# A change to a kernel

A Trainium2 kernel in Tile for eight cores. Each change is traced through the code before it is run; then its result is given, and at the end why.

## The inputs

From the reference program:

~~~python
kernel_name = 'mk_flamingo_gated_d1_seqx_r8_3b777a'
~~~

The reference program's inputs, by name, type and shape, before any split over the cores:

~~~text
x: bfloat16 [4, 256, 128]
ctx_2048: bfloat16 [4, 256, 256]
mask_BxS2_fk1: bfloat16 [4, 256]
g_xattn: bfloat16 [1]
g_ffn: bfloat16 [1]
L0_xattn_W_src: bfloat16 [256, 256]
L0_xattn_b_src: bfloat16 [256]
L0_xattn_W_tgt: bfloat16 [128, 128]
L0_xattn_b_tgt: bfloat16 [128]
L0_xattn_W_out: bfloat16 [128, 256]
L0_xattn_b_out: bfloat16 [128]
L0_ffn_router_w: bfloat16 [128, 8]
L0_ffn_router_b: bfloat16 [8]
L0_ffn_w1: bfloat16 [8, 128, 1024]
L0_ffn_b1: bfloat16 [8, 1024]
L0_ffn_w2: bfloat16 [8, 512, 128]
L0_ffn_b2: bfloat16 [8, 128]
~~~

## The kernel

This version passes the check below.

~~~python
from concourse import bass, mybir
BF = mybir.dt.bfloat16
F32 = mybir.dt.float32
I32 = mybir.dt.int32
I16 = mybir.dt.int16
U32 = mybir.dt.uint32
ALU = mybir.AluOpType
ACT = mybir.ActivationFunctionType
AX = mybir.AxisListType
def input_shard_spec():
    b = ("core_a", "core_b")
    return {
        "x": (b, "hbm", None),
        "ctx_2048": (b, None, None),
        "mask_BxS2_fk1": (b, None),
    }
def kernel(tc, ins, outs):
    nc = tc.nc
    out = outs[0]
    x, ctx, mask = ins["x"], ins["ctx_2048"], ins["mask_BxS2_fk1"]
    g_x, g_f = ins["g_xattn"], ins["g_ffn"]
    W_src, b_src = ins["L0_xattn_W_src"], ins["L0_xattn_b_src"]
    W_tgt, b_tgt = ins["L0_xattn_W_tgt"], ins["L0_xattn_b_tgt"]
    W_out, b_out = ins["L0_xattn_W_out"], ins["L0_xattn_b_out"]
    r_w, r_b = ins["L0_ffn_router_w"], ins["L0_ffn_router_b"]
    w1, b1 = ins["L0_ffn_w1"], ins["L0_ffn_b1"]
    w2, b2 = ins["L0_ffn_w2"], ins["L0_ffn_b2"]
    P = 128
    CAP = 48
    V, S, G, T = nc.vector, nc.scalar, nc.gpsimd, nc.tensor
    with tc.sbuf_pool(name="sb", bufs=1) as sb, tc.psum_pool(name="ps", bufs=1) as psp, tc.psum_pool(name="psw", bufs=1) as pswp, tc.manual_schedule():
        def bank(k, dt=F32):
            n = 512 if dt == F32 else 1024
            return psp.tile([P, n], dt, name=f"bank{k}", tag=f"bank{k}")
        def st(shape, dt, name):
            return sb.tile(shape, dt, name=name)
        def mm(out, lhsT, rhs, start, stop):
            T.matmul(out, lhsT=lhsT, rhs=rhs, start=start, stop=stop, skip_group_check=True)
        x_sb = st([P, P], BF, "x_sb")
        ctx_sb = st([P, 2, 256], BF, "ctx_sb")
        wsrc_sb = st([P, 2, 256], BF, "wsrc_sb")
        wtgt_sb = st([P, P], BF, "wtgt_sb")
        wout_sb = st([P, 256], BF, "wout_sb")
        mbc = st([P, 256], BF, "mbc")
        tmbc = st([P, P], BF, "tmbc")
        gg = st([P, 2], BF, "gg")
        bsrc = st([P, 256], BF, "bsrc")
        btgt = st([P, P], BF, "btgt")
        bout = st([P, P], BF, "bout")
        rb = st([P, 8], BF, "rb")
        rw = st([P, 8], BF, "rw")
        b1_sb = st([P, 1024], BF, "b1_sb")
        b2_sb = st([P, P], BF, "b2_sb")
        w1_sb = st([P, 8, 1024], BF, "w1_sb")
        w2_sb = st([P, 4, 8, P], BF, "w2_sb")
        ones = st([P, 512], BF, "ones")
        mones = st([P, P], BF, "mones")
        rones = st([P, P], BF, "rones")
        c32 = st([P, 256], BF, "c32")
        ident = st([P, P], BF, "ident")
        ident2 = st([P, P, 2], BF, "ident2")
        sel = st([P, 3, 8, CAP], BF, "sel")
        blk = st([P, 8, 64], BF, "blk")
        tri = st([P, P], BF, "tri")
        pow2 = st([P, 8], BF, "pow2")
        pinv = st([P, 8], BF, "pinv")
        D = st([P, 8, 64], BF, "D")
        aT = st([P, 4, 8, 64], BF, "aT")
        pm = st([P, 2], F32, "pm")
        pmi = st([P, 2], I32, "pmi")
        iota8 = st([P, 8], F32, "iota8")
        epst = st([P, 1], F32, "epst")
        mone1 = st([P, 2], F32, "mone1")
        vaug = st([P, 2, 8, 17], BF, "vaug")
        nc.scalar.preload_act_table_set("natural_log_exp_and_others")
        V.memset(ones[:], 1.0)
        V.memset(btgt[:], 0.0)
        V.memset(bsrc[:], 0.0)
        V.memset(bout[:], 0.0)
        V.memset(b1_sb[:], 0.0)
        V.memset(b2_sb[:], 0.0)
        nc.sync.dma_start(out=x_sb[:], in_=x[0, :, :])
        nc.scalar.dma_start(out=ctx_sb[:], in_=ctx[0, :, :].rearrange("(c p) f -> p c f", p=P))
        nc.sync.dma_start(out=wsrc_sb[:], in_=W_src[:, :].rearrange("(c p) f -> p c f", p=P))
        nc.scalar.dma_start(out=wtgt_sb[:], in_=W_tgt[:, :])
        pid = nc.sync.partition_id()
        nc.scalar.dma_start(out=wout_sb[:], in_=W_out[:, :])
        nc.scalar.dma_start(out=gg[:, 0:1], in_=g_x[:].partition_broadcast(P))
        nc.scalar.dma_start(out=gg[:, 1:2], in_=g_f[:].partition_broadcast(P))
        nc.sync.dma_start(out=tmbc[:], in_=mask[0, bass.ds((pid % 2) * P, P)].partition_broadcast(P))
        nc.sync.dma_start(out=b1_sb[0:8, :], in_=b1[:, :])
        nc.sync.dma_start(out=b2_sb[0:8, :], in_=b2[:, :])
        for e in range(0, 8, 2):
            nc.sync.dma_start(out=w1_sb[:, e : e + 2, :], in_=w1[e : e + 2, :, :].rearrange("e d f -> d e f"))
        for c in range(4):
            nc.sync.dma_start(out=w2_sb[:, c, :, :], in_=w2[:, c * P : (c + 1) * P, :].rearrange("e p d -> p e d"))
        G.memset(ident[:], 1.0)
        G.affine_select(out=ident[:], in_=ident[:], pattern=[[-1, P]], compare_op=ALU.is_equal, fill=0.0, base=0, channel_multiplier=1)
        G.iota(pmi[:], pattern=[[0, 2]], base=0, channel_multiplier=1)
        G.dma_start(out=mbc[:], in_=mask[0, :].partition_broadcast(P))
        G.dma_start(out=btgt[0:1, :], in_=b_tgt[:].unsqueeze(0))
        G.dma_start(out=bsrc[0:1, :], in_=b_src[:].unsqueeze(0))
        G.dma_start(out=bout[0:1, :], in_=b_out[:].unsqueeze(0))
        G.dma_start(out=rw[:], in_=r_w[:, :])
        G.dma_start(out=rb[:], in_=r_b[:].partition_broadcast(P))
        G.tensor_copy(ident2[:], ident[:].unsqueeze(2).to_broadcast([P, P, 2]))
        V.memset(epst[:], 1e-5)
        V.memset(mone1[:], -1.0)
        V.memset(mones[:], -1.0)
        V.memset(rones[:], 1.0 / P)
        V.memset(c32[:], 1.0 / 32.0)
        V.memset(vaug[:, :, :, 16:17], 1.0)
        V.tensor_scalar(out=pmi[:], in0=pmi[:], scalar1=16, scalar2=None, op0=ALU.bitwise_and)
        V.tensor_scalar(out=pm[:, 1:2], in0=pmi[:, 1:2], scalar1=1.0 / 64.0, scalar2=None, op0=ALU.mult)
        V.tensor_scalar(out=pm[:, 0:1], in0=pm[:, 1:2], scalar1=-1.0, scalar2=0.25, op0=ALU.mult, op1=ALU.add)
        warm = pswp.tile([P, 512], F32, name="warm")
        def fill(k, n=256):
            for _ in range(k):
                mm(warm[:, 0:n], ones[:, 0:P], ones[:, 0:n], True, True)
        def rstd_of(mv, nm):
            ln = st([P, 1], F32, nm + "_ln")
            rs = st([P, 1], F32, nm + "_rs")
            S.activation(ln[:], mv[:, 1:2], ACT.Ln, bias=epst[:])
            S.activation(rs[:], ln[:], ACT.Exp, scale=-0.5)
            return rs
        ctxT = st([P, 2, 256], BF, "ctxT")
        wkT = st([P, 2, P], BF, "wkT")
        wvT = st([P, 2, P], BF, "wvT")
        wqT = st([P, P], BF, "wqT")
        woT = st([P, 2, P], BF, "woT")
        xnT = st([P, P], BF, "xnT")
        mb = st([P, 256], BF, "mb")
        tmx = st([P, 2, P], BF, "tmx")
        kT = st([P, 256], BF, "kT")
        qx = st([P, 2, P], BF, "qx")
        xn = st([P, P], BF, "xn")
        bs1 = st([P, 6], F32, "bs1")
        mv1 = st([P, 2], F32, "mv1")
        fill(5, 512)
        V.bn_stats(bs1[:], x_sb[:])
        V.bn_aggr(mv1[:], bs1[:])
        rs1 = rstd_of(mv1, "ln1")
        V.tensor_scalar(out=xn[:], in0=x_sb[:], scalar1=mv1[:, 0:1], scalar2=rs1[:], op0=ALU.subtract, op1=ALU.mult)
        def flip(k, dst_engine, dst, blocks):
            pt = bank(k, BF)
            n = len(blocks) * P
            for i, blk in enumerate(blocks):
                T.transpose(pt[:, i * P : (i + 1) * P], blk, ident[:])
            return lambda: dst_engine(dst, pt[:, 0:n])
        e0 = flip(0, S.copy, ctxT[:, 0, :], [ctx_sb[:, c, 0:P] for c in range(2)])
        e1 = flip(1, V.tensor_copy, ctxT[:, 1, :], [ctx_sb[:, c, P : 2 * P] for c in range(2)])
        e0()
        e2 = flip(2, S.copy, wkT[:].rearrange("p a b -> p (a b)"), [wsrc_sb[:, 0, fc * P : (fc + 1) * P] for fc in range(2)])
        pkq = bank(6)
        pk, pq = pkq[:, 0:256], pkq[:, 256 : 256 + P]
        mm(pq, btgt[:], ones[:, 0:P], True, False)
        mm(pk, bsrc[:, 0:P], ones[:, 0:256], False, False)
        e3 = flip(3, V.tensor_copy, xnT[:], [xn[:]])
        e4 = flip(4, V.tensor_copy, wqT[:], [wtgt_sb[:]])
        e1()
        e2()
        V.tensor_scalar(out=mb[:], in0=mbc[:], scalar1=0.0, scalar2=-1e30, op0=ALU.is_equal, op1=ALU.mult)
        e3()
        e4()
        for fc in range(2):
            mm(pk, wkT[:, fc, :], ctxT[:, fc, :], False, fc == 1)
        mm(pq, wqT[:], xnT[:], False, True)
        e5 = flip(5, S.copy, wvT[:].rearrange("p a b -> p (a b)"), [wsrc_sb[:, 1, fc * P : (fc + 1) * P] for fc in range(2)])
        e5()
        for i in range(2):
            V.tensor_scalar(out=tmx[:, i, :], in0=tmbc[:], scalar1=pm[:, i : i + 1], scalar2=None, op0=ALU.mult)
        V.tensor_tensor(out=kT[:], in0=pk, in1=mbc[:], op=ALU.mult)
        V.tensor_tensor(out=qx[:], in0=pq.unsqueeze(1).to_broadcast([P, 2, P]), in1=tmx[:], op=ALU.mult)
        eg = st([P, 2], F32, "eg")
        tg = st([P, 2], F32, "tg")
        tgh = st([P, 1], F32, "tgh")
        G.tensor_scalar(out=eg[:], in0=gg[:], scalar1=40.0, scalar2=2.0, op0=ALU.min, op1=ALU.mult)
        S.activation(eg[:], eg[:], ACT.Exp)
        G.tensor_scalar(out=eg[:], in0=eg[:], scalar1=1.0, scalar2=None, op0=ALU.add)
        G.tensor_tensor(out=tg[:], in0=eg[:], in1=mone1[:], op=ALU.pow)
        G.tensor_scalar(out=tg[:], in0=tg[:], scalar1=-2.0, scalar2=1.0, op0=ALU.mult, op1=ALU.add)
        wo_raw = st([P, 256], BF, "wo_raw")
        e6 = flip(0, S.copy, wo_raw[:], [wout_sb[:, fc * P : (fc + 1) * P] for fc in range(2)])
        e6()
        mx = st([P, 8], BF, "mx")
        R = st([P, 4, P, 2], BF, "R")
        at = st([P, 4, 2, 2, P], BF, "at")
        qd = [slice(32 * j, 32 * j + 32) for j in range(4)]
        v1s = [None] * 4
        v2s = [None] * 4
        for j in range(4):
            v1s[j] = bank(1 + j)[:].rearrange("p (i s) -> p i s", i=2)
            mm(v1s[j], c32[qd[j], 0:P], mb[qd[j], :].unsqueeze(1).to_broadcast([32, 2, 256]), True, False)
        fill(2)
        for i in range(2):
            for j in range(4):
                mm(v1s[j][:, i, :], qx[qd[j], i, :], kT[qd[j], :], False, True)
        rwc = st([P, 8], F32, "rwc")
        def scoreT(js):
            for j in js:
                v2s[j] = bank((6, 0, 1, 2)[j])[:].rearrange("p (c n) -> p c n", c=2)
            for c in range(2):
                for j in js:
                    mm(v2s[j][:, c, :], mb[qd[j], c * P : (c + 1) * P], c32[qd[j], :], c == 0, False)
            for c in range(2):
                for j in js:
                    mm(v2s[j][:, c, :], kT[qd[j], c * P : (c + 1) * P], qx[qd[j], :, :].rearrange("p i t -> p (i t)"), False, False)
        for j in range(4):
            V.tensor_reduce(out=mx[:, 2 * j : 2 * j + 2], in_=v1s[j], axis=AX.X, op=ALU.max)
            (V if j == 3 else G).tensor_tensor(
                out=R[:, j, :, :], in0=ident2[:], in1=mx[:, 2 * j : 2 * j + 2].unsqueeze(1).to_broadcast([P, P, 2]), op=ALU.mult
            )
        scoreT(range(2))
        pv = bank(5)
        for c in range(2):
            mm(pv[:, c * P : (c + 1) * P], ones[:, 0:P], bsrc[:, P:256], c == 0, False)
        for c in range(2):
            mm(pv[:, 256 + c : 257 + c], mbc[:, c * P : (c + 1) * P], rones[:, 0:1], False, True)
        for c in range(2):
            for fc in range(2):
                mm(pv[:, c * P : (c + 1) * P], ctxT[:, fc, c * P : (c + 1) * P], wvT[:, fc, :], False, fc == 1)
        mm(pv[:, 258:266], rones[:], rw[:], False, True)
        fill(2)
        V.tensor_tensor(out=rwc[:], in0=rw[:], in1=pv[:, 258:266], op=ALU.subtract)
        mcol = st([P, 2], F32, "mcol")
        V.tensor_copy(mcol[:], pv[:, 256:258])
        for c in range(2):
            V.tensor_scalar(out=vaug[:, c, :, 0:16], in0=pv[:, c * P : (c + 1) * P].rearrange("p (h d) -> p h d", d=16), scalar1=mcol[:, c : c + 1], scalar2=None, op0=ALU.mult)
        V.tensor_scalar(out=woT[:].rearrange("p a b -> p (a b)"), in0=wo_raw[:], scalar1=tg[:, 0:1], scalar2=None, op0=ALU.mult)
        boutg = st([P, P], BF, "boutg")
        V.tensor_scalar(out=boutg[:], in0=bout[:], scalar1=tg[:, 0:1], scalar2=None, op0=ALU.mult)
        V.memset(D[:], 0.0)
        V.memset(aT[:], 0.0)
        G.memset(tri[:], 1.0)
        G.affine_select(out=tri[:], in_=tri[:], pattern=[[1, P]], compare_op=ALU.is_gt, fill=0.0, base=0, channel_multiplier=-1)
        G.iota(iota8[:], pattern=[[1, 8]], base=0, channel_multiplier=0, allow_small_or_imprecise_dtypes=True)
        G.iota(pow2[:].bitcast(I16), pattern=[[128, 8]], base=127 * 128, channel_multiplier=0)
        G.iota(pinv[:].bitcast(I16), pattern=[[-128, 8]], base=127 * 128, channel_multiplier=0)
        G.memset(blk[:], 1.0)
        G.affine_select(out=blk[:], in_=blk[:], pattern=[[-1, 8], [0, 64]], compare_op=ALU.is_equal, fill=0.0, base=0, channel_multiplier=1)
        G.iota(sel[:, 0, :, :].bitcast(I16), pattern=[[128, 8], [1, CAP]], base=134 * 128, channel_multiplier=0)
        G.tensor_scalar(out=tgh[:], in0=tg[:, 1:2], scalar1=0.5, scalar2=None, op0=ALU.mult)
        G.tensor_scalar(out=b2_sb[:], in0=b2_sb[:], scalar1=2.0, scalar2=None, op0=ALU.mult)
        G.iota(sel[:, 1, :, :].bitcast(I16), pattern=[[128, 8], [1, CAP]], base=134 * 128 + CAP, channel_multiplier=0)
        G.memset(sel[:, 2, :, :], 0.0)
        G.iota(sel[:, 2, :, 0 : P - 2 * CAP].bitcast(I16), pattern=[[128, 8], [1, P - 2 * CAP]], base=134 * 128 + 2 * CAP, channel_multiplier=0)
        def sub_exp(j):
            for c in range(2):
                mm(v2s[j][:, c, :].rearrange("p (i t) -> p i t", i=2), mones[:], R[:, j, :, :].rearrange("p t i -> p i t"), False, True)
            S.activation(at[:, j, :, :, :].rearrange("p c i t -> p c (i t)"), v2s[j], ACT.Exp)
        def attnv(j):
            for i in range(2):
                for c in range(2):
                    mm(av[:, 2 * j + i, :], at[:, j, c, i, :], vaug[:, c, 2 * j + i, :], j == 0 and i == 0 and c == 0, c == 1)
        scoreT([2])
        sub_exp(0)
        scoreT([3])
        sub_exp(1)
        sub_exp(2)
        px2 = bank(3)
        px2T = bank(4)
        mm(px2T[:, 0:P], x_sb[:], ident[:], True, False)
        mm(px2[:, 0:P], ident[:], x_sb[:], True, False)
        sub_exp(3)
        mm(px2T[:, 0:P], boutg[:], ones[:, 0:P], False, False)
        mm(px2T[:, 0:P], woT[:, 0, :], xnT[:], False, False)
        mm(px2[:, 0:P], ones[:, 0:P], boutg[:], False, False)
        mm(px2[:, 0:P], xnT[:], woT[:, 0, :], False, False)
        pav = bank(5)
        av = pav[:, 0:136].rearrange("p (h d) -> p h d", d=17)
        attnv(0)
        attnv(1)
        attnv(2)
        fill(2)
        attnv(3)
        fill(4)
        rc = st([P, 8], F32, "rc")
        V.reciprocal(rc[:].unsqueeze(2), av[:, :, 16:17])
        upd = st([P, 8, 16], BF, "upd")
        V.tensor_tensor(out=upd[:], in0=av[:, :, 0:16], in1=rc[:].unsqueeze(2).to_broadcast([P, 8, 16]), op=ALU.mult)
        updT = st([P, P], BF, "updT")
        flip(6, V.tensor_copy, updT[:], [upd[:].rearrange("p h d -> p (h d)")])()
        fill(2)
        mm(px2[:, 0:P], updT[:], woT[:, 1, :], False, True)
        mm(px2T[:, 0:P], woT[:, 1, :], updT[:], False, True)
        x2T = st([P, P], F32, "x2T")
        S.copy(x2T[:], px2T[:, 0:P])
        bs2 = st([P, 6], F32, "bs2")
        mv2 = st([P, 2], F32, "mv2")
        V.bn_stats(bs2[:], px2[:, 0:P])
        V.bn_aggr(mv2[:], bs2[:])
        x2 = st([P, P], F32, "x2")
        S.copy(x2[:], px2[:, 0:P])
        rs2 = rstd_of(mv2, "ln2")
        fill(2)
        pl = bank(0)
        mm(pl[:, 0:8], x2T[:], rwc[:], True, True)
        h = [bank(1), bank(2), bank(5), bank(6)]
        def seed(t, c, two):
            f0 = two * 512 + c * P
            mm(t[:, 0 : 8 * CAP].rearrange("p (e s) -> p e s", s=CAP), b1_sb[:, f0 : f0 + P], blk[:, :, 0:CAP], True, False)
        for c in range(2):
            for two in range(2):
                seed(h[2 * c + two], c, two)
        mm(pl[:, 8:16], ones[:, 0:P], pow2[:], False, False)
        x2n = st([P, P], BF, "x2n")
        G.tensor_scalar(out=x2n[:], in0=x2[:], scalar1=mv2[:, 0:1], scalar2=rs2[:], op0=ALU.subtract, op1=ALU.mult)
        nc.scalar.preload_act_table_set("exp_and_others")
        lg = st([P, 8], F32, "lg")
        V.scalar_tensor_tensor(out=lg[:], in0=pl[:, 0:8], scalar=rs2[:], in1=rb[:], op0=ALU.mult, op1=ALU.add)
        m8 = st([P, 8], F32, "m8")
        i8 = st([P, 8], U32, "i8")
        V.max(m8[:], lg[:])
        V.max_index(i8[:], m8[:], lg[:])
        ohw = st([P, 8], BF, "ohw")
        V.scalar_tensor_tensor(out=ohw[:], in0=iota8[:], scalar=i8[:, 0:1], in1=pow2[:], op0=ALU.is_equal, op1=ALU.mult)
        fill(5)
        mm(pl[:, 8:16], tri[:], ohw[:], False, True)
        mm(pl[:, 16:24], ones[:, 0:P], ohw[:], False, True)
        key8 = st([P, 8], F32, "key8")
        key = st([P, 1], F32, "key")
        V.scalar_tensor_tensor(out=key8[:], in0=iota8[:], scalar=i8[:, 0:1], in1=pl[:, 8:16], op0=ALU.is_equal, op1=ALU.mult, accum_out=key[:])
        xs = st([P, 8, CAP], BF, "xs")
        th = [st([P, 8 * CAP], BF, f"th{c}") for c in range(4)]
        DT = st([P, 4, P], BF, "DT")
        yb = st([P, 4, P], BF, "yb")
        cnt8 = st([1, 8], F32, "cnt8")
        cnt = st([1, 1], F32, "cnt")
        cnti = st([1, 1], I32, "cnti")
        def place(p, q):
            V.tensor_scalar(out=D[:, 4 * q : 4 * q + 4, 0:CAP], in0=sel[:, p, 4 * q : 4 * q + 4, :], scalar1=key[:], scalar2=None, op0=ALU.is_equal)
        def pick(t, q):
            mm(t[:, 0 : 4 * CAP].rearrange("p (e s) -> p e s", s=CAP), x2n[:], D[:, 4 * q : 4 * q + 4, 0:CAP], True, True)
        def xs_of(eng, t, q):
            eng(xs[:, 4 * q : 4 * q + 4, :].rearrange("p e s -> p (e s)"), t[:, 0 : 4 * CAP])
        def dtr(t):
            for k in range(4):
                T.transpose(t[:, k * P : (k + 1) * P], D[:, 2 * k : 2 * k + 2, :].rearrange("p e s -> p (e s)"), ident[:])
        def up(c, hg, ha):
            for two, t in ((1, hg), (0, ha)):
                f0 = two * 512 + c * P
                for e in range(8):
                    mm(t[:, e * CAP : (e + 1) * CAP], w1_sb[:, e, f0 : f0 + P], xs[:, e, :], False, e == 7)
        def glu(c, hg, ha):
            S.activation(th[c][:], hg[:, 0 : 8 * CAP], ACT.Tanh, scale=0.5)
            V.scalar_tensor_tensor(
                out=aT[:, c, :, 0:CAP], in0=th[c][:].rearrange("p (e s) -> p e s", s=CAP), scalar=1.0,
                in1=ha[:, 0 : 8 * CAP].rearrange("p (e s) -> p e s", s=CAP), op0=ALU.add, op1=ALU.mult,
            )
        def yseed(y):
            for k in range(4):
                mm(y[k // 2][:, (k % 2) * P : (k % 2 + 1) * P], blk[:, 2 * k : 2 * k + 2, :].rearrange("p e s -> p (e s)"), b2_sb[:], k % 2 == 0, False)
        def down(c, y):
            for e in (0, 5, 2, 7, 4, 1, 6, 3):
                k, r = e // 2, 64 * (e % 2)
                mm(y[k // 2][r : r + 64, (k % 2) * P : (k % 2 + 1) * P], aT[:, c, e, :], w2_sb[:, c, e, :], False, c == 3)
        def y_of(eng, y, q):
            eng(yb[:, 2 * q : 2 * q + 2, :].rearrange("p k d -> p (k d)"), y[q][:, 0 : 2 * P])
        h += [bank(3), bank(4)]
        wb = warm[:].bitcast(BF)
        y = [pl, warm]
        for q in range(2):
            place(0, q)
            pick(h[4 + q], q)
        xs_of(S.copy, h[4], 0)
        xs_of(V.tensor_copy, h[5], 1)
        dtr(wb)
        V.tensor_tensor(out=cnt8[:], in0=pl[0:1, 16:24], in1=pinv[0:1, :], op=ALU.mult)
        V.tensor_reduce(out=cnt[:], in_=cnt8[:], axis=AX.X, op=ALU.max)
        V.tensor_copy(cnti[:], cnt[:])
        S.copy(DT[:].rearrange("p k t -> p (k t)"), wb[:, 0 : 4 * P])
        up(0, h[1], h[0])
        glu(0, h[1], h[0])
        up(1, h[3], h[2])
        glu(1, h[3], h[2])
        seed(h[5], 2, 1)
        seed(h[4], 2, 0)
        up(2, h[5], h[4])
        glu(2, h[5], h[4])
        yseed(y)
        seed(h[1], 3, 1)
        seed(h[0], 3, 0)
        up(3, h[1], h[0])
        glu(3, h[1], h[0])
        down(0, y)
        down(1, y)
        down(2, y)
        ET = mybir.EngineType
        most = nc.values_load(cnti[0:1, 0:1], engines=[ET.PE, ET.DVE, ET.Activation])
        down(3, y)
        y_of(S.copy, y, 0)
        y_of(V.tensor_copy, y, 1)
        pz = h[2]
        for k in range(4):
            mm(pz[:, 0:P], DT[:, k, :], yb[:, k, :], k == 0, k == 3)
        with tc.If(most > CAP):
            for p in (1, 2):
                for q in range(2):
                    place(p, q)
                    pick(h[4 + q], q)
                    xs_of(V.tensor_copy, h[4 + q], q)
                hb = h[3][:].bitcast(BF)
                dtr(hb)
                S.copy(DT[:].rearrange("p k t -> p (k t)"), hb[:, 0 : 4 * P])
                yseed(y)
                for c in range(4):
                    seed(h[1], c, 1)
                    seed(h[0], c, 0)
                    up(c, h[1], h[0])
                    glu(c, h[1], h[0])
                    down(c, y)
                y_of(S.copy, y, 0)
                y_of(V.tensor_copy, y, 1)
                for k in range(4):
                    mm(pz[:, 0:P], DT[:, k, :], yb[:, k, :], False, k == 3)
        fin = st([P, P], BF, "fin")
        V.scalar_tensor_tensor(out=fin[:], in0=pz[:, 0:P], scalar=tgh[:], in1=x2[:], op0=ALU.mult, op1=ALU.add)
        every = st([P, 8, P], BF, "every")
        with tc.collective(replica_groups=[list(range(8))], shared_outs=[every[:]], sems=1) as cc:
            (recv,) = cc.sems
            cc.remote_dma_broadcast_einops(every[:], fin[:], remote_sem=recv, repeat="R (i k) d -> S (R i) k d", sizes={"k": 8})
            cc.wait_inc(recv, 16, acquire=[every[:]])
        nc.sync.dma_start(out=out[:, :, :].rearrange("b s d -> (b s) d").rearrange("(p k) d -> p k d", k=8), in_=every[:])
~~~

## The check

Each version is built for the chip and then run in the instruction-level simulator with its race detector on. The run must end, and the outputs must be finite and agree with the reference within bounds. A version can fail by a data race, a semaphore race, a deadlock, NaN or inf, wrong values, a read of memory that it has not written, or a refusal by the build. The simulator fills memory that was never written with NaN and refuses most reads of bytes that still belong to an earlier tile. Tile gives a tile its slot at its first write; tiles of one tag take their slots in the order in which the code first writes them, while other ready work may be reordered; a deadlock over slots is found when the kernel is built. The race detector takes semaphore waits and drains, with what follows from them, as order. Queue order serves between TensorE's matmuls and transposes, except in the row-tile case below; on another engine it does not order a compute instruction's write after an earlier compute instruction's read, whatever the distance. It also counts as data races, when nothing orders them, two engines on one PSUM bank and 32-partition quadrant, reads included; two matmuls from different row tiles of one tiling mode into one bank and quadrant; and two Pool instructions in which different Q7 cores both read or both write the same 16 partitions, the cores being counted from each operand's start partition. A wait on an engine's compute instruction covers its earlier compute instructions. Most reads of SBUF or PSUM bytes last written under another tensor's name are refused, padding included.

## Change 1, to the kernel above

~~~diff
--- before.py
+++ after.py
@@ -26,7 +26,7 @@
     w1, b1 = ins["L0_ffn_w1"], ins["L0_ffn_b1"]
     w2, b2 = ins["L0_ffn_w2"], ins["L0_ffn_b2"]
     P = 128
-    CAP = 48
+    CAP, CAP_BITS = 48, 0x4240
     V, S, G, T = nc.vector, nc.scalar, nc.gpsimd, nc.tensor
     with tc.sbuf_pool(name="sb", bufs=1) as sb, tc.psum_pool(name="ps", bufs=1) as psp, tc.psum_pool(name="psw", bufs=1) as pswp, tc.manual_schedule():
         def bank(k, dt=F32):
@@ -63,7 +63,7 @@
         blk = st([P, 8, 64], BF, "blk")
         tri = st([P, P], BF, "tri")
         pow2 = st([P, 8], BF, "pow2")
-        pinv = st([P, 8], BF, "pinv")
+        thr = st([P, 8], BF, "thr")
         D = st([P, 8, 64], BF, "D")
         aT = st([P, 4, 8, 64], BF, "aT")
         pm = st([P, 2], F32, "pm")
@@ -229,18 +229,18 @@
         V.tensor_scalar(out=woT[:].rearrange("p a b -> p (a b)"), in0=wo_raw[:], scalar1=tg[:, 0:1], scalar2=None, op0=ALU.mult)
         boutg = st([P, P], BF, "boutg")
         V.tensor_scalar(out=boutg[:], in0=bout[:], scalar1=tg[:, 0:1], scalar2=None, op0=ALU.mult)
-        V.memset(D[:], 0.0)
-        V.memset(aT[:], 0.0)
         G.memset(tri[:], 1.0)
         G.affine_select(out=tri[:], in_=tri[:], pattern=[[1, P]], compare_op=ALU.is_gt, fill=0.0, base=0, channel_multiplier=-1)
         G.iota(iota8[:], pattern=[[1, 8]], base=0, channel_multiplier=0, allow_small_or_imprecise_dtypes=True)
         G.iota(pow2[:].bitcast(I16), pattern=[[128, 8]], base=127 * 128, channel_multiplier=0)
-        G.iota(pinv[:].bitcast(I16), pattern=[[-128, 8]], base=127 * 128, channel_multiplier=0)
+        G.iota(thr[:].bitcast(I16), pattern=[[128, 8]], base=CAP_BITS, channel_multiplier=0)
         G.memset(blk[:], 1.0)
         G.affine_select(out=blk[:], in_=blk[:], pattern=[[-1, 8], [0, 64]], compare_op=ALU.is_equal, fill=0.0, base=0, channel_multiplier=1)
         G.iota(sel[:, 0, :, :].bitcast(I16), pattern=[[128, 8], [1, CAP]], base=134 * 128, channel_multiplier=0)
         G.tensor_scalar(out=tgh[:], in0=tg[:, 1:2], scalar1=0.5, scalar2=None, op0=ALU.mult)
         G.tensor_scalar(out=b2_sb[:], in0=b2_sb[:], scalar1=2.0, scalar2=None, op0=ALU.mult)
+        G.memset(D[:, :, CAP:64], 0.0)
+        G.memset(aT[:, :, :, CAP:64], 0.0)
         G.iota(sel[:, 1, :, :].bitcast(I16), pattern=[[128, 8], [1, CAP]], base=134 * 128 + CAP, channel_multiplier=0)
         G.memset(sel[:, 2, :, :], 0.0)
         G.iota(sel[:, 2, :, 0 : P - 2 * CAP].bitcast(I16), pattern=[[128, 8], [1, P - 2 * CAP]], base=134 * 128 + 2 * CAP, channel_multiplier=0)
@@ -295,19 +295,19 @@
         fill(2)
         pl = bank(0)
         mm(pl[:, 0:8], x2T[:], rwc[:], True, True)
-        h = [bank(1), bank(2), bank(5), bank(6)]
+        h = [bank(1), bank(2), bank(5), bank(6), bank(4), bank(3)]
         def seed(t, c, two):
             f0 = two * 512 + c * P
             mm(t[:, 0 : 8 * CAP].rearrange("p (e s) -> p e s", s=CAP), b1_sb[:, f0 : f0 + P], blk[:, :, 0:CAP], True, False)
-        for c in range(2):
+        for c in range(3):
             for two in range(2):
                 seed(h[2 * c + two], c, two)
-        mm(pl[:, 8:16], ones[:, 0:P], pow2[:], False, False)
         x2n = st([P, P], BF, "x2n")
         G.tensor_scalar(out=x2n[:], in0=x2[:], scalar1=mv2[:, 0:1], scalar2=rs2[:], op0=ALU.subtract, op1=ALU.mult)
         nc.scalar.preload_act_table_set("exp_and_others")
         lg = st([P, 8], F32, "lg")
         V.scalar_tensor_tensor(out=lg[:], in0=pl[:, 0:8], scalar=rs2[:], in1=rb[:], op0=ALU.mult, op1=ALU.add)
+        mm(pl[:, 8:16], ones[:, 0:P], pow2[:], False, False)
         m8 = st([P, 8], F32, "m8")
         i8 = st([P, 8], U32, "i8")
         V.max(m8[:], lg[:])
@@ -325,22 +325,23 @@
         DT = st([P, 4, P], BF, "DT")
         yb = st([P, 4, P], BF, "yb")
         cnt8 = st([1, 8], F32, "cnt8")
-        cnt = st([1, 1], F32, "cnt")
-        cnti = st([1, 1], I32, "cnti")
+        over = st([1, 1], F32, "over")
         def place(p, q):
             V.tensor_scalar(out=D[:, 4 * q : 4 * q + 4, 0:CAP], in0=sel[:, p, 4 * q : 4 * q + 4, :], scalar1=key[:], scalar2=None, op0=ALU.is_equal)
         def pick(t, q):
-            mm(t[:, 0 : 4 * CAP].rearrange("p (e s) -> p e s", s=CAP), x2n[:], D[:, 4 * q : 4 * q + 4, 0:CAP], True, True)
+            mm(t.rearrange("p (e s) -> p e s", s=CAP), x2n[:], D[:, 4 * q : 4 * q + 4, 0:CAP], True, True)
         def xs_of(eng, t, q):
-            eng(xs[:, 4 * q : 4 * q + 4, :].rearrange("p e s -> p (e s)"), t[:, 0 : 4 * CAP])
+            eng(xs[:, 4 * q : 4 * q + 4, :].rearrange("p e s -> p (e s)"), t)
         def dtr(t):
             for k in range(4):
                 T.transpose(t[:, k * P : (k + 1) * P], D[:, 2 * k : 2 * k + 2, :].rearrange("p e s -> p (e s)"), ident[:])
+        def up_half(c, t, two):
+            f0 = two * 512 + c * P
+            for e in range(8):
+                mm(t[:, e * CAP : (e + 1) * CAP], w1_sb[:, e, f0 : f0 + P], xs[:, e, :], False, e == 7)
         def up(c, hg, ha):
-            for two, t in ((1, hg), (0, ha)):
-                f0 = two * 512 + c * P
-                for e in range(8):
-                    mm(t[:, e * CAP : (e + 1) * CAP], w1_sb[:, e, f0 : f0 + P], xs[:, e, :], False, e == 7)
+            up_half(c, hg, 1)
+            up_half(c, ha, 0)
         def glu(c, hg, ha):
             S.activation(th[c][:], hg[:, 0 : 8 * CAP], ACT.Tanh, scale=0.5)
             V.scalar_tensor_tensor(
@@ -356,49 +357,46 @@
                 mm(y[k // 2][r : r + 64, (k % 2) * P : (k % 2 + 1) * P], aT[:, c, e, :], w2_sb[:, c, e, :], False, c == 3)
         def y_of(eng, y, q):
             eng(yb[:, 2 * q : 2 * q + 2, :].rearrange("p k d -> p (k d)"), y[q][:, 0 : 2 * P])
-        h += [bank(3), bank(4)]
-        wb = warm[:].bitcast(BF)
+        wb = warm[:].bitcast(BF)[:, 512:1024]
         y = [pl, warm]
+        px = [pl[:, 256 : 256 + 4 * CAP], warm[:, 0 : 4 * CAP]]
         for q in range(2):
             place(0, q)
-            pick(h[4 + q], q)
-        xs_of(S.copy, h[4], 0)
-        xs_of(V.tensor_copy, h[5], 1)
+            pick(px[q], q)
+        xs_of(S.copy, px[0], 0)
+        xs_of(V.tensor_copy, px[1], 1)
         dtr(wb)
-        V.tensor_tensor(out=cnt8[:], in0=pl[0:1, 16:24], in1=pinv[0:1, :], op=ALU.mult)
-        V.tensor_reduce(out=cnt[:], in_=cnt8[:], axis=AX.X, op=ALU.max)
-        V.tensor_copy(cnti[:], cnt[:])
-        S.copy(DT[:].rearrange("p k t -> p (k t)"), wb[:, 0 : 4 * P])
+        V.scalar_tensor_tensor(out=cnt8[:], in0=pl[0:1, 16:24], scalar=1.0, in1=thr[0:1, :], op0=ALU.mult, op1=ALU.is_gt, accum_out=over[:])
+        V.tensor_copy(DT[:].rearrange("p k t -> p (k t)"), wb[:, 0 : 4 * P])
         up(0, h[1], h[0])
         glu(0, h[1], h[0])
         up(1, h[3], h[2])
         glu(1, h[3], h[2])
-        seed(h[5], 2, 1)
-        seed(h[4], 2, 0)
         up(2, h[5], h[4])
         glu(2, h[5], h[4])
+        seed(h[1], 3, 1)
+        up_half(3, h[1], 1)
         yseed(y)
-        seed(h[1], 3, 1)
         seed(h[0], 3, 0)
-        up(3, h[1], h[0])
+        up_half(3, h[0], 0)
         glu(3, h[1], h[0])
         down(0, y)
         down(1, y)
         down(2, y)
         ET = mybir.EngineType
-        most = nc.values_load(cnti[0:1, 0:1], engines=[ET.PE, ET.DVE, ET.Activation])
+        full = nc.values_load(over[0:1, 0:1].bitcast(I32), engines=[ET.PE, ET.DVE, ET.Activation])
         down(3, y)
         y_of(S.copy, y, 0)
         y_of(V.tensor_copy, y, 1)
         pz = h[2]
         for k in range(4):
             mm(pz[:, 0:P], DT[:, k, :], yb[:, k, :], k == 0, k == 3)
-        with tc.If(most > CAP):
+        with tc.If(full != 0, preferred_fallthrough_block=False):
             for p in (1, 2):
                 for q in range(2):
                     place(p, q)
-                    pick(h[4 + q], q)
-                    xs_of(V.tensor_copy, h[4 + q], q)
+                    pick(h[4 + q][:, 0 : 4 * CAP], q)
+                    xs_of(V.tensor_copy, h[4 + q][:, 0 : 4 * CAP], q)
                 hb = h[3][:].bitcast(BF)
                 dtr(hb)
                 S.copy(DT[:].rearrange("p k t -> p (k t)"), hb[:, 0 : 4 * P])
~~~

### Trace

1. Hunks in order.
- `CAP_BITS = 0x4240` is new. SBUF tile `thr` replaces `pinv`.
- The two V memsets of `D` and `aT` are replaced by G memsets of columns `CAP:64`. The `pinv` iota becomes a `thr` iota.
- `h` now has six banks (1, 2, 5, 6, 4, 3), and six seeds are issued early. The `pow2` matmul moves behind the `lg` read.
- `cnt` and `cnti` give way to `over`. `pick` and `xs_of` take slices, and `up` is split through `up_half`.
- Gathers land in `pl[:, 256:448]` and `warm[:, 0:192]`. `wb` becomes the upper half of `warm`. The `DT` copy moves from S to V.
- The late seeds for c=2 are dropped, and `yseed` moves between the two halves of `up(3)`.
- The condition becomes `full != 0` with a fallthrough argument.

2. Threshold constant. 0x4240 has exponent field 0x84 = 132, so 2^5 = 32, and mantissa 64/128, giving 48.0. A step of 128 in the bits raises the exponent by one, so `thr[e]` = 48·2^e. The last is 16960 + 896 = 17856, inside int16. `pl[:, 16:24]` holds the sum of `ohw`, which is count_e·2^e. So `is_gt` is true exactly when count_e > 48, matching `most > CAP`.

3. `over`. Does `accum_out` sum or multiply? The kept `key` line uses `op1=ALU.mult` over eight terms with at most one non-zero and needs that term, so the accumulation is not a product. `over` is 0.0, 1.0 or 2.0, since 128 tokens admit at most two counts above 48. The bits are 0, 0x3f800000 or 0x40000000, all non-negative as int32, so `full != 0` is right. The tile is F32, which avoids the int32 rejection the Trainium skill gives for accumulator reads; the bitcast is only on the load. Operands: one PSUM input (`pl`) and one SBUF input (`thr`), both at partition 0, which is legal on VectorE. How `If` treats the extra argument is not printed.

4. Pads of `D`. `dtr` reads `D[:, 2k:2k+2, :]`, 64 columns per expert. Who writes 0:48? `place(0,0)` writes experts 0–3 and `place(0,1)` writes 4–7, both before `dtr`. Columns 48:64 come from `G.memset(D[:, :, CAP:64], 0.0)`, earlier. Every byte is written under the name `D`, and the cross-engine dependency is tracked by Tile.

5. Pads of `aT`. `down(c)` reads `aT[:, c, e, :]`. `glu(c)` writes 0:CAP for all experts, and the G memset covers the rest for all four c. `glu(3)` precedes `down(0)` and `down(3)`. Both memsets start at partition 0 and are SBUF only, so each Q7 core stays on its own partitions.

6. Slots of banks 4 and 3. `h[4] = bank(4)` follows `px2T`, and `h[5] = bank(3)` follows `px2`. Could the seeds precede the last reads? The readers are `S.copy(x2T...)`, `V.bn_stats(...)` and `S.copy(x2...)`, all written above the seeds, so the slot release waits for them. Deadlock? Those readers need only the final `px2`/`px2T` matmuls, issued earlier on PE. First-write order within each tag remains `flip`'s `pt`, v1s, px2 or px2T, then h.

7. Early seeds surviving to `up(2)`. A first matmul with start clears a whole bank's bits. The old picks went to banks 3 and 4; the new ones do not. Between the seeds and `up(2, h[5], h[4])` nothing else targets banks 3 and 4, so bias plus products accumulate. Parity: c=2, two=0 goes to h[4] and two=1 to h[5]; `up` sends hg=h[5] to two=1. Consistent.

8. `pow2` matmul. `mm(pl[:, 0:8], ..., True, True)` clears the bank's bits; the `pow2` matmul overwrites 8:16 and sets them; `tri` then adds. Now it waits for V's `lg` read, which depends on no later PE work.

9. Gather in `pl`. Columns 256:448 are bytes 1024–1792, inside the bank. `pick(px[0],0)` has start True and clears bits for columns 0:24 too. Is any group still open there? `tri` and the count matmul were issued before it, and the PSUM rules on the Trainium skill's PSUM page say only bits are cleared, not data. So counts in 16:24 remain readable. The next writer of 0:256 is `yseed`, restarting with `k % 2 == 0`; it follows the `over` read in the code.

10. Bank conflicts in `pl`. S copies `px[0]` while V reads `pl[0:1, 16:24]`: the same bank and quadrant 0, disjoint columns. This is the riskiest pair, since read against read also collides. Both go through the one tile `pl`, and Tile's bank tracker serialises any same-bank pair of two engines within a tensor, whatever the columns. V's `key` read and PE's pick are held apart likewise.

11. Gather in `warm`. `px[1]` takes bytes 0–768; `wb` takes bf16 columns 512:1024, bytes 1024–2048, so four 128-column transposes fit. The data of `px[1]` would survive anyway, and `dtr` waits for V's `xs_of` by bank. V then reads `over` and copies `DT`. PE runs picks, `dtr`, then `up(0)`, which needs `xs`; S fills its half independently. No cycle forms: `xs_of` on V precedes the `DT` copy that waits for `dtr`.

12. Output accumulators. `yseed` overwrites `warm[:, 0:256]`, bytes 0–1024, after the reads of `px[1]` and `wb`. k=2 starts and k=3 finds cleared bits, so it overwrites. Nothing with start touches `pl` or `warm` until the `down`s finish; no `fill` follows.

13. `up(3)` split. `seed(h[1],3,1)` waits for `glu(0)`'s tanh; `up_half(3,h[1],1)` follows. `seed(h[0],3,0)` and its half come after `yseed`, in different banks. `glu(3)` reads both.

14. The branch. `pick(h[4 + q][:, 0:192], q)` uses banks 4 and 3 after `glu(2)` has read them; shapes equal the old ones. `hb` in h[3] is untouched, and `DT` and `yb` are rewritten under tracked dependencies.

15. Forecast: no fault stands. The riskiest new access is S and V both reading `pl`, closed by both slices belonging to the single tile `pl`, where Tile orders same-bank pairs. Residual doubt lies in the unprinted handling of the new `If` argument and the bitcast load. A pass is expected.

Verdict before the run: it passes the check (chance of passing: 86 in 100).

### Result

The version passed the check.

## Why change 1 passed

A near version was refused by the build:

~~~text
AssertionError: tensor_tensor on nc.gpsimd: max with in0 dt.float32, in1 dt.float32 and out dt.float32 has no Pool-engine datapath: with a floating-point out the Pool engine runs only pow, or add, subtract and mult on floating-point inputs (neuron-cc: NCC_IBIR766 "the Pool engine only supports pow/add/subtract/mult for float TensorTensor", or NCC_IXCG966 / NCC_IXCG083 when in0 is a 32- or 64-bit integer); use nc.vector.tensor_tensor
~~~

From that version to this one (the hunks that bear on the fault; one other is left out):

~~~diff
--- before.py
+++ after.py
@@ -27,5 +27,5 @@
     w2, b2 = ins["L0_ffn_w2"], ins["L0_ffn_b2"]
     P = 128
-    CAP = 48
+    CAP, CAP_BITS = 48, 0x4240
     V, S, G, T = nc.vector, nc.scalar, nc.gpsimd, nc.tensor
     with tc.sbuf_pool(name="sb", bufs=1) as sb, tc.psum_pool(name="ps", bufs=1) as psp, tc.psum_pool(name="psw", bufs=1) as pswp, tc.manual_schedule():
@@ -234,5 +234,5 @@
         G.iota(iota8[:], pattern=[[1, 8]], base=0, channel_multiplier=0, allow_small_or_imprecise_dtypes=True)
         G.iota(pow2[:].bitcast(I16), pattern=[[128, 8]], base=127 * 128, channel_multiplier=0)
-        G.iota(pinv[:].bitcast(I16), pattern=[[-128, 8]], base=127 * 128, channel_multiplier=0)
+        G.iota(thr[:].bitcast(I16), pattern=[[128, 8]], base=CAP_BITS, channel_multiplier=0)
         G.memset(blk[:], 1.0)
         G.affine_select(out=blk[:], in_=blk[:], pattern=[[-1, 8], [0, 64]], compare_op=ALU.is_equal, fill=0.0, base=0, channel_multiplier=1)
@@ -326,5 +326,5 @@
         yb = st([P, 4, P], BF, "yb")
         cnt8 = st([1, 8], F32, "cnt8")
-        cnti = st([1, 1], I32, "cnti")
+        over = st([1, 1], F32, "over")
         def place(p, q):
             V.tensor_scalar(out=D[:, 4 * q : 4 * q + 4, 0:CAP], in0=sel[:, p, 4 * q : 4 * q + 4, :], scalar1=key[:], scalar2=None, op0=ALU.is_equal)
@@ -367,8 +367,5 @@
         xs_of(V.tensor_copy, px[1], 1)
         dtr(wb)
-        V.tensor_tensor(out=cnt8[:], in0=pl[0:1, 16:24], in1=pinv[0:1, :], op=ALU.mult)
-        for n in (4, 2):
-            G.tensor_tensor(out=cnt8[:, 0:n], in0=cnt8[:, 0:n], in1=cnt8[:, n : 2 * n], op=ALU.max)
-        G.tensor_tensor(out=cnti[:], in0=cnt8[:, 0:1], in1=cnt8[:, 1:2], op=ALU.max)
+        V.scalar_tensor_tensor(out=cnt8[:], in0=pl[0:1, 16:24], scalar=1.0, in1=thr[0:1, :], op0=ALU.mult, op1=ALU.is_gt, accum_out=over[:])
         V.tensor_copy(DT[:].rearrange("p k t -> p (k t)"), wb[:, 0 : 4 * P])
         up(0, h[1], h[0])
@@ -388,5 +385,5 @@
         down(2, y)
         ET = mybir.EngineType
-        most = nc.values_load(cnti[0:1, 0:1], engines=[ET.PE, ET.DVE, ET.Activation])
+        full = nc.values_load(over[0:1, 0:1].bitcast(I32), engines=[ET.PE, ET.DVE, ET.Activation])
         down(3, y)
         y_of(S.copy, y, 0)
@@ -395,5 +392,5 @@
         for k in range(4):
             mm(pz[:, 0:P], DT[:, k, :], yb[:, k, :], k == 0, k == 3)
-        with tc.If(most > CAP, preferred_fallthrough_block=False):
+        with tc.If(full != 0, preferred_fallthrough_block=False):
             for p in (1, 2):
                 for q in range(2):
~~~

The count test is one VectorE instruction: `in0=pl[0:1, 16:24]`, `op1=ALU.is_gt`, `accum_out=over[:]`. It has one PSUM input, as the PSUM skill page requires of VectorE. `CAP_BITS` 0x4240 is bf16 48.0. The `thr` iota's step of 128 doubles it per expert, so each count·2^e is compared with 48·2^e, exactly the old test `most > CAP`. A sum of ones and zeros has non-zero bits exactly when some expert overflows, so `full != 0` holds after the bitcast.

The near version folded the maximum with `G.tensor_tensor(out=cnt8[:, 0:n], ..., op=ALU.max)`. All three operands are F32 there, which is the dtype triple the message names; the fold into I32 `cnti` does not match it. The rule comes from the message and concerns `tensor_tensor`: with a floating-point out, Pool runs only pow, or add, subtract and mult on floating-point inputs. The starting kernel's maximum was `V.tensor_reduce`, on VectorE. The passing version has no Pool maximum.

The other risk is ScalarE copying `px[0]` while VectorE reads `pl[0:1, 16:24]` in the same bank. Both are slices of one tile, and Tile serialises two engines on one bank within a tensor.

On a chip. No chip run of this version is shown, and a pass in the simulator leaves that open.

The trace in hindsight. The forecast was right. Step 11 is loose where it says that V reads `over`: that instruction reads `pl` and `thr` and writes `over`. Steps 2 and 3 decided the count test: 0x84 is 132, giving 32·1.5 = 48, and 16960 + 896 = 17856 fits int16; three experts above 48 would need 147 of the 128 tokens. Steps 9 to 12 decided the shared banks: columns 256:448 are bytes 1024 to 1792, and `px[1]` ends at byte 768, below `wb` at 1024. Step 3 inferred summing from the kept `key` line. Steps 3 and 15 left the `If` argument and the bitcast load open; the pass settles that the build accepts both. Whether the run took the branch is not shown.

To carry over. When a small reduction or comparison moves between engines, check the operation and all operand dtypes against what that engine runs. When a float flag is loaded as int32, check that its bits are zero exactly when the flag is.
